# A change to a kernel

A Trainium2 kernel in raw Bass. Each change is traced through the code before it is run; then its result is given, and at the end why.

## The inputs

The reference program's inputs, by name, type and shape:

~~~text
x: float32 [8, 1024, 128]
adj: float32 [8, 1024, 1024]
nodemask: int32 [8, 1024]
L0_gnn_W_w: float32 [128, 128]
L0_gnn_W_b: float32 [128]
L0_gnn_a_w: float32 [256]
L0_gnn_a_b: float32 []
L1_gnn_Wr1: float32 [128, 128]
L1_gnn_Wx1: float32 [128, 128]
L1_gnn_b1: float32 [128]
L1_gnn_g1: float32 [128]
L1_gnn_be1: float32 [128]
L1_gnn_Wr2: float32 [128, 128]
L1_gnn_Wx2: float32 [128, 128]
L1_gnn_b2: float32 [128]
L1_gnn_g2: float32 [128]
L1_gnn_be2: float32 [128]
L1_gnn_Wr3: float32 [128, 128]
L1_gnn_Wx3: float32 [128, 128]
L1_gnn_b3: float32 [128]
L1_gnn_g3: float32 [128]
L1_gnn_be3: float32 [128]
L1_gnn_Wl: float32 [384, 128]
L1_gnn_bl: float32 [128]
L2_gnn_weight: float32 [128, 128]
L2_gnn_bias: float32 [128]
L3_gnn_U: float32 [128, 128]
~~~

## The kernel

This version passes the check below. Parts that the changes do not touch are left out, as marked.

~~~python
import itertools
from contextlib import ExitStack
import concourse.bass as bass
from concourse import mybir
ALU = mybir.AluOpType
ACT = mybir.ActivationFunctionType
F32 = mybir.dt.float32
BF16 = mybir.dt.bfloat16
F16 = mybir.dt.float16
I32 = mybir.dt.int32
F8 = mybir.dt.float8e5
U16 = mybir.dt.uint16
AX = mybir.AxisListType.X
P = 128
HALF = 512
LN_EPS = 1e-5
# ... lines 17 to 23 stand in the diff
ROWS_OF_LAYER = {1: [(g, jb) for g in (0, 1) for jb in range(8)], 2: [(g, jb) for g in (2, 3) for jb in range(8)]}
FLAG_MAX = 0x43000000
class Shapes:
    def __init__(self, x, adj):
        self.B, self.N, self.D = x.shape
        self.NB = self.N // P
        self.T = self.B * self.NB
        self.NH = self.N // HALF
        self.HB = HALF // P
        assert self.D == P and self.B % 2 == 0 and self.N % HALF == 0
def per_pair(engine, B, body):
    if B > 2:
        with engine.Fori(0, B // 2 - 1) as g:
            for parity in range(2):
                body(g * 2 + parity, parity, False)
    for parity in range(2):
        body(B - 2 + parity, parity, parity == 1)
def block_rows(tensor3, b, nb):
    g = tensor3[b] if isinstance(b, int) else tensor3[bass.ds(b, 1)].rearrange("o m n -> (o m) n")
    return g[nb * P:(nb + 1) * P, :]
def graph(tensor3, b):
    if isinstance(b, int):
        return tensor3[b].rearrange("(t p) n -> p t n", p=P)
    return tensor3[bass.ds(b, 1)].rearrange("o (t p) n -> p (o t) n", p=P)
def tiles(tensor, b, nb):
    return tensor[:, bass.ds(b * nb, nb)] if not isinstance(b, int) else tensor[:, b * nb:(b + 1) * nb]
def along_features(col, d):
    return col.unsqueeze(2).to_broadcast([P, col.shape[1], d])
def along_tiles(row, t):
    return row.unsqueeze(1).to_broadcast([P, t, row.shape[1]])
def norm_buffers(sb, sem, tag, NB):
    return dict(stat=sb(f"{tag}_stat", [P, 3, NB], F32), part=sb(f"{tag}_part", [P, NB, 6], F32), pair=sb(f"{tag}_pair", [P, NB, 2], F32),
                mean_ready=sem(f"{tag}_mean_ready"), std_ready=sem(f"{tag}_std_ready"), scale_ready=sem(f"{tag}_scale_ready"),
                passed=sem(f"{tag}_passed"))
def norm_mean(nc, dve, x, w):
    v = nc.vector
    for t in range(x.shape[1]):
        v.bn_stats(w["part"][:, t, :], x[:, t, :])
    dve.drain()
    for t in range(x.shape[1]):
        last = v.bn_aggr(w["pair"][:, t, :], w["part"][:, t, :])
    last.then_inc(w["mean_ready"], 1)
def norm_scale(nc, dve, w, b):
    s, v = w["stat"], nc.vector
    dve.wait_ge(w["std_ready"], b + 1)
    v.reciprocal(s[:, 1, :], s[:, 0, :])
    dve.drain()
    v.scalar_tensor_tensor(s[:, 2, :], s[:, 1, :], -1.0, w["pair"][:, :, 0], ALU.mult, ALU.mult).then_inc(w["scale_ready"], 1)
# ... lines 72 to 99 left out
    def sem(self, name):
        self.sems.append(self.nc.alloc_semaphore(f"{self.tag}_{name}"))
        return self.sems[-1]
# ... lines 103 to 117 left out
def attention_phase(nc, z, A, K):
    B, N, NB, D, T = z.B, z.N, z.NB, z.D, z.T
# ... lines 120 to 124 left out
    with Scope(nc, "att") as s:
# ... lines 126 to 166 left out
        with nc.Block() as block:
# ... lines 168 to 319 left out
            def _(dve):
# ... lines 321 to 343 left out
                def finish(i, k):
# ... lines 345 to 356 left out
                    for e in range(4):
                        xs = K["X"][:, tile + e, :]
                        last = v.scalar_tensor_tensor(xs, a[:, e // 2, e % 2, 0:D], q4[:, 2, e // 2, e % 2:e % 2 + 1], xs,
                                                      ALU.mult, ALU.add)
                    dve.drain().then_inc(sums_done, 1)
                dve.wait_ge(small_loaded, 16 * 5)
                for half in range(2):
                    last = v.tensor_copy(abc[:, half, :], acol[:, half:half + 1].to_broadcast([P, P]))
                last.then_inc(abc_ready, 1)
                mean(0)
                scale(0)
                dve.wait_ge(v_done, 1)
                v.tensor_copy(av[:], pv)
                v.tensor_copy(ac[:, 0:2], pc[:, 0:2])
                dve.drain()
                v.tensor_tensor(ac[:, 0:1], ac[:, 0:1], ab[:], ALU.add)
                dve.drain()
                score_sums(0)
                mean(1)
                scale(1)
                dve.wait_ge(shapes_ready, 1)
                v.tensor_copy(K["back8"][:, N - P:N], dstep[:], saturate=False)
                v.tensor_copy(K["fore8"][:, 0:P], dfore[:], saturate=False)
                v.tensor_scalar(K["minus8"][:], K["ident16"][:], -1.0, None, ALU.mult, saturate=False)
                v.tensor_copy(K["ident8"][:], K["ident16"][:], saturate=False)
                v.tensor_scalar(K["big8"][:], K["ident16"][:], 4096.0, None, ALU.mult, saturate=False)
                v.tensor_copy(K["low8"][:], dlow[:], saturate=False)
                for i in range(B):
                    bits(i, 0)
                    bits(i, 1)
                    if i + 1 < B:
                        score_sums(i + 1)
                    if i + 2 < B:
                        mean(i + 2)
                    bits(i, 2)
                    bits(i, 3)
                    finish(i, 0)
                    if i + 2 < B:
                        scale(i + 2)
                    finish(i, 1)
                    if i == 1:
                        dve.wait_ge(mask_loaded, 16)
                        v.tensor_copy(maskf, maski[:]).then_inc(mask_ready, 1)
                dve.wait_ge(mask_turned, 1)
                v.tensor_copy(K["mask"][:], pm)
                dve.drain()
                v.tensor_tensor(K["mask2"][:], K["mask"][:], K["mask"][:], ALU.mult)
# ... lines 404 to 410 stand in the diff
    by_vector = [4, 3, 2, 1] + [0] * (NB - 4)
    first, second, third = range(0, 3), range(3, 6), range(6, 8)
    def own_pieces(nb):
        return [(lo, min(lo + HALF, N)) for lo in range(nb * P, N, HALF)]
    def far_pieces(nb):
        f0 = (nb + 1) * P
        return [(lo, min(lo + HALF, N)) for lo in range(f0, N, HALF)]
    with Scope(nc, "rem") as s:
        cand = [s.sb(f"cand{i}", [P, B, 2 * P], F16) for i in range(2)]
        final = [s.sb(f"final{i}", [P, B, 2 * P], BF16) for i in range(2)]
        entry = [s.sb(f"entry{i}", [P, B, 2 * P], BF16) for i in range(2)]
        stays = s.sb("stays", [P, B, N], F8)
        stay_stored = [s.sem(f"stay_stored{b}") for b in range(B)]
        hit = s.sb("hit", [P, B, 2 * P], BF16)
        dist = [s.sb(f"dist{i}", [P, N], F16) for i in range(TF)]
        w = s.sb("w", [P, 19, B], F32)
# ... lines 427 to 433 stand in the diff
        shift = [s.sb(f"shift{i}", [P, B], F32) for i in range(2)]
        minus1, minus4096 = s.sb("minus1", [P, 1], F32), s.sb("minus4096", [P, 1], F32)
        moved = s.sb("moved", [P, B], BF16)
        flag = s.sb("flag", [1, 1], F32)
        flag_bits = flag[:].bitcast(I32)
        ring = [s.ps(f"ring{i}", [P, 2 * HALF]) for i in range(RING)]
        pl = s.ps("pl", [P, HALF // B, B])
        pk = s.ps("pk", [P, HALF // B, B])
        minus_ready, pl_clear = s.sem("minus_ready"), s.sem("pl_clear")
        ring_ready, ring_free, cand_ready = s.sem("ring_ready"), s.sem("ring_free"), s.sem("cand_ready")
        par_ready, hit_ready, lost_ready, moved_ready, flag_sum, flag_ready = (s.sem(n) for n in (
            "par_ready", "hit_ready", "lost_ready", "moved_ready", "flag_sum", "flag_ready"))
        spar, shit, slost = s.sem("slow_par"), s.sem("slow_hit"), s.sem("slow_lost")
        far_params, far_ready, far_stay, cur_ready, pl_summed = (s.sem(n) for n in (
            "far_params", "far_ready", "far_stay", "cur_ready", "pl_summed"))
        def of_block(name, nb):
            return K[name][:].rearrange("p (b t) -> p t b", t=NB)[:, nb, :]
        def column(name, nb, b):
            return K[name][:, b * NB + nb:b * NB + nb + 1]
        def current_number(nb, b):
            return sum(B - k for k in by_vector[:nb]) + b + 1
        def own_number(nb, b):
# ... lines 456 to 461 stand in the diff
            @block.sync
            def _(sp):
                for nb in range(NB - 1):
                    n0, f0 = nb * P, (nb + 1) * P
                    for b in range(B):
                        sp.wait_ge(far_stay, nb * B + b + 1)
                        sp.dma_start(T8[:, b, nb + 1:NB, n0:f0], stays[:, b, P:N - n0].rearrange("p (m n) -> p m n", n=P))\
                            .then_inc(stay_stored[b], 16)
                for b in range(B):
                    sp.wait_ge(stay_stored[b], 16 * (NB - 1))
            @block.tensor
            def _(pe):
                t = nc.tensor
                slot = itertools.count()
                def take():
                    q = next(slot)
                    if q >= RING:
                        pe.wait_ge(ring_free, q - RING + 1)
                    return ring[q % RING]
                def add(out, lhsT, rhs):
                    return t.matmul(out, lhsT, rhs, start=False, stop=True, skip_group_check=True)
                def codes(nb, c):
                    o = take()
                    n0 = nb * P
                    for e in range(4):
                        b = 4 * c + e
                        blocks = (list(range(nb + 1, NB)) if nb >= SPLIT else [nb + 1]) + [nb]
                        for mb in blocks:
                            k = P if mb == nb else wide(nb)
                            u0 = N - P if mb == nb else N - 2 * P if mb == nb + 1 else 0
                            t.matmul(o[:, e * 2 * P:e * 2 * P + k], T8[:, b, mb, n0:n0 + P], K["back8"][:, u0:u0 + k],
                                     start=(mb == blocks[0]), stop=False)
                        t.matmul(o[:, e * 2 * P:e * 2 * P + wide(nb)], K["big8"][:], T8[:, b, nb, n0:n0 + wide(nb)], start=False, stop=False)
                        mm = t.matmul(o[:, e * 2 * P:e * 2 * P + P], K["low8"][:], K["minus8"][:], start=False, stop=True)
                    mm.then_inc(ring_ready, 1)
                def row_counts(nb):
                    for b in range(B):
                        for mb in range(nb, NB if nb >= SPLIT else nb + 2):
                            add(pl[:, nb, b:b + 1], T8[:, b, mb, nb * P:(nb + 1) * P], K["ones8"][:, 0:1])
                def row_counts_beyond(nb):
                    for b in range(B):
                        for mb in range(nb + 2, NB):
                            add(beyond_counts(nb)[:, b:b + 1], T8[:, b, mb, nb * P:(nb + 1) * P], K["ones8"][:, 0:1])
                def near_counts(nb):
                    for b in range(B):
                        add(pl[:, nb + 1, b:b + 1], T8[:, b, nb, (nb + 1) * P:(nb + 2) * P], K["ones8"][:, 0:1])
                def far_codes(nb, graphs):
                    n0, f0 = nb * P, (nb + 1) * P
                    for b in graphs:
                        if f0 < N:
                            o = take()
                        for lo, hi in far_pieces(nb):
                            for mb in range(NB - 1, lo // P - 1, -1):
                                top = min(hi, (mb + 1) * P)
                                u0 = lo - mb * P + N - P
                                mm = t.matmul(o[:, lo - f0:top - f0], T8[:, b, mb, n0:n0 + P], K["back8"][:, u0:u0 + top - lo],
                                              start=(mb == NB - 1), stop=(mb == lo // P))
                        if f0 < N:
                            mm.then_inc(ring_ready, 1)
                def current(nb, graphs):
                    for b in graphs:
                        if b >= B - by_vector[nb]:
                            continue
                        pe.wait_ge(far_stay, nb * B + b + 1)
                        n0 = nb * P
                        o = take()
                        for lo, hi in own_pieces(nb):
                            t.matmul(o[:, lo - n0:hi - n0], K["ident8"][:], T8[:, b, nb, lo:hi], start=True, stop=False)
                            mm = t.matmul(o[:, lo - n0:hi - n0], K["ident8"][:], stays[:, b, lo - n0:hi - n0], start=False, stop=True)
                        mm.then_inc(ring_ready, 1)
                def far_counts(nb, graphs):
                    for b in graphs:
                        if b >= B - by_vector[nb]:
                            pe.wait_ge(own_ready, own_number(nb, b))
                        else:
                            pe.wait_ge(cur_ready, current_number(nb, b))
                        for jb in range(nb + 2, NB):
                            add(pl[:, jb, b:b + 1], T8[:, b, nb, jb * P:(jb + 1) * P], K["ones8"][:, 0:1])
                        if nb < LOW:
                            for jb in range(LOW, NB):
                                add(pl[:, NB + jb - LOW, b:b + 1], T8[:, b, nb, jb * P:(jb + 1) * P], K["ones8"][:, 0:1])
                def lost(nb, spans, par, hits, n, done):
                    i = nb % 2
                    pe.wait_ge(par, n)
                    for h in spans:
                        sl = slice(h * P, (h + 1) * P)
                        for b in range(B):
                            t.matmul(pk[:, h, b:b + 1], final[i][:, b, sl], ev[:, b:b + 1], start=(h == 0 and b == 0), stop=False,
                                     skip_group_check=True)
                            add(pk[:, h, b:b + 1], entry[i][:, b, sl], sp_[:, b:b + 1])
                    for g in range(2):
                        pe.wait_ge(hits, 2 * n - 1 + g)
                        for h in spans:
# ... lines 555 to 597 stand in the diff
                        pe.drain().then_inc(pl_summed, 1)
                        far_codes(nb, first)
                    pe.wait_ge(flag_ready, nb + 1)
                    go = pe.value_load(flag_bits, min_val=0, max_val=FLAG_MAX)
                    with pe.If(go > 0):
                        with pe.Fori(0, SLOW) as k:
                            lost(nb, spans, spar, shit, k + 1, slost)
            @block.scalar
            def _(act):
                a = nc.scalar
                slot = itertools.count()
                cast = itertools.count()
                def take():
                    q = next(slot)
                    act.wait_ge(ring_ready, q + 1)
                    return ring[q % RING]
                def codes(nb, c):
                    if nb < SPLIT:
                        act.wait_ge(bias_ready, nb + 1)
                    o = take()
                    if nb < SPLIT:
                        for e in range(4):
                            b = 4 * c + e
                            last = a.activation(cand[nb % 2][:, b, 0:wide(nb)], o[:, e * 2 * P:e * 2 * P + wide(nb)],
                                                ACT.Identity, bias=beyond[nb % 2][:, b:b + 1])
                        last.then_inc(cand_ready, 1)
                    else:
                        a.activation(cand[nb % 2][:, 4 * c:4 * c + 4, 0:wide(nb)], o[:].rearrange("p (e k) -> p e k", e=4)[:, :, 0:wide(nb)],
                                     ACT.Identity, bias=minus4096[:, 0:1]).then_inc(cand_ready, 1)
                    act.drain().then_inc(ring_free, 1)
                def distances(nb, graphs):
                    act.wait_ge(far_params, nb + 1)
                    for b in graphs:
                        n = next(cast)
                        d = dist[n % TF]
                        if n >= TF:
                            act.wait_ge(far_stay, n - TF + 1)
                        bias = shift[nb % 2][:, b:b + 1]
                        a.activation(d[:, 0:P], cand[nb % 2][:, b, 0:P], ACT.Abs, bias=bias)
                        if nb < NB - 1:
                            o = take()
                            a.activation(d[:, P:N - nb * P], o[:, 0:N - (nb + 1) * P], ACT.Abs, bias=bias)
                            act.drain().then_inc(ring_free, 1)
                        act.drain().then_inc(far_ready, 1)
                def current(nb, graphs):
                    for b in graphs:
                        if b >= B - by_vector[nb]:
                            continue
                        o = take()
                        a.activation(T8[:, b, nb, nb * P:N], o[:, 0:N - nb * P], ACT.Relu, bias=minus1[:, 0:1], saturate=False)
                        act.drain().then_inc(ring_free, 1)
                        act.sem_inc(cur_ready, 1)
                act.wait_ge(minus_ready, 1)
                norm_root(nc, act, K, row, 0)
                for c in range(B // 4):
                    codes(0, c)
                for nb in range(NB):
                    prev = nb - 1
# ... lines 656 to 670 stand in the diff
                norm_apply(nc, act, lambda t: K["X"][:, t, :], K["h"][:], row, 0, first_h)
                distances(NB - 1, range(B))
            @block.vector
            def _(dve):
                v = nc.vector
                num, near, fhh, dn, two, od, c1, base, half, kprev, u, e1, e2, s1, a1, b1, b2, lim10, lim2 = (w[:, i] for i in range(19))
                v.memset(minus1[:], -1.0)
                v.memset(minus4096[:], -4096.0).then_inc(minus_ready, 1)
                v.memset(pl[:], 0.0).then_inc(pl_clear, 1)
                def limits(nb):
                    ok = of_block("maskok", nb)
                    v.tensor_scalar(y16[:], base, 0.5, INT16 - 0.25, ALU.mult, ALU.add)
                    v.scalar_tensor_tensor(dn, base, DENSE_ROW, ok, ALU.is_gt, ALU.mult)
                    v.scalar_tensor_tensor(two, base, 2.0, ok, ALU.is_ge, ALU.mult)
                    v.tensor_scalar(half, base, 0.5, INT16 - 0.25, ALU.mult, ALU.add)
                    v.scalar_tensor_tensor(lim10, base, -DENSE_ROW, ok, ALU.add, ALU.mult)
                    v.scalar_tensor_tensor(lim2, base, -1.0, ok, ALU.add, ALU.mult)
                    dve.drain()
                def parameters(k, ready, last):
                    count = base
                    if k is not None:
                        v.scalar_tensor_tensor(y16[:], k, -0.5, half, ALU.mult, ALU.add)
                        v.tensor_tensor(dn, k, lim10, ALU.is_lt)
                        v.tensor_tensor(two, k, lim2, ALU.is_lt)
                        v.tensor_tensor(num, base, k, ALU.subtract)
                        dve.drain()
                        count = num
                    v.scalar_tensor_tensor(od, y16[:], -2.0, count, ALU.mult, ALU.add)
                    v.scalar_tensor_tensor(c1, y16[:], 1.0, dn, ALU.add, ALU.mult)
                    v.tensor_tensor(sp_[:], two, dn, ALU.subtract)
                    if last:
                        v.tensor_scalar(fhh, y16[:], -INT16, 0.5, ALU.add, ALU.mult)
                    dve.drain()
                    v.scalar_tensor_tensor(ev[:], od, 0.5 - 2.0 * INT16, dn, ALU.is_lt, ALU.mult).then_inc(ready, 1)
                def hits(nb, k, done):
                    for b in range(B):
                        last = v.tensor_scalar(hit[:, b, 0:k], cand[nb % 2][:, b, 0:k], 1.0, c1[:, b:b + 1], ALU.add, ALU.is_equal)
                        if b % 4 == 3:
                            last.then_inc(done, 1)
                def far_parameters(nb, flagged):
                    v.tensor_tensor(u, ev[:], fhh, ALU.mult)
                    v.scalar_tensor_tensor(e1, sp_[:], 31744.0, dn, ALU.mult, ALU.add)
                    v.scalar_tensor_tensor(e2, sp_[:], 32769.0, dn, ALU.mult, ALU.add)
                    v.scalar_tensor_tensor(a1, num, 2048.0, dn, ALU.add, ALU.mult)
                    v.scalar_tensor_tensor(b1, sp_[:], 31744.0, c1, ALU.mult, ALU.add)
                    dve.drain()
                    v.tensor_tensor(near, e1, c1, ALU.subtract)
                    v.scalar_tensor_tensor(of_block("kd", nb), e2, -1.0, u, ALU.add, ALU.add)
                    v.tensor_tensor(b2, b1, u, ALU.subtract)
                    if not flagged:
                        dve.wait_ge(flag_sum, nb + 1)
                        v.tensor_reduce(flag[:], pk[0:1, 2, :], AX, ALU.max)
                        dve.drain().then_inc(flag_ready, 1)
                    dve.drain()
                    v.tensor_tensor(shift[nb % 2][:], near, u, ALU.add)
                    v.tensor_tensor(of_block("kb", nb), b2, a1, ALU.subtract)
                    if nb + 1 < SPLIT:
                        v.scalar_tensor_tensor(s1, pk[:, 1, :], 4096.0, beyond[(nb + 1) % 2][:], ALU.subtract, ALU.subtract)
                    else:
                        v.tensor_copy(s1, pk[:, 1, :])
                    dve.drain()
                def candidates(nb, h):
                    gs, i, k = slice(h * B // 2, (h + 1) * B // 2), nb % 2, wide(nb)
                    dve.wait_ge(cand_ready, 2 * nb + h + 1)
                    v.tensor_scalar(final[i][:, gs, 0:k], cand[i][:, gs, 0:k], 1024.0, None, ALU.is_equal)
                    v.tensor_scalar(entry[i][:, gs, 0:k], cand[i][:, gs, 0:k], 1024.0, None, ALU.is_ge)
                    dve.drain()
                def staying(nb, graphs):
                    n0 = nb * P
                    for b in graphs:
                        n = nb * B + b
                        d = dist[n % TF]
                        dve.wait_ge(far_ready, n + 1)
                        if nb < NB - 1:
                            if nb > 0:
                                dve.wait_ge(stay_stored[b], 16 * nb)
                                if b < B - by_vector[nb - 1]:
                                    dve.wait_ge(cur_ready, current_number(nb - 1, b))
                            if b >= B - by_vector[nb]:
                                rest = T8[:, b, nb, n0:N]
                                v.scalar_tensor_tensor(rest, d[:, 0:N - n0], column("kd", nb, b), rest, ALU.not_equal, ALU.mult,
                                                       saturate=False).then_inc(own_ready, 1)
                            v.tensor_scalar(stays[:, b, 0:N - n0], d[:, 0:N - n0], column("kd", nb, b), None,
                                            ALU.not_equal, saturate=False).then_inc(far_stay, 1)
                        else:
# ... lines 756 to 764 stand in the diff
                for nb in range(NB):
                    prev = nb - 1
                    more = nb < NB - 1
                    dve.wait_ge(pl_summed, nb + 1)
                    if nb > 0:
# ... lines 770 to 792 stand in the diff
                    with dve.If(go > 0):
                        with dve.Fori(0, SLOW) as k:
                            parameters(pk[:, 0, :], spar, True)
                            hits(nb, wide(nb), shit)
                            dve.wait_ge(slost, k + 1)
                        dve.drain()
                        far_parameters(nb, True)
                        for sm in (spar, shit, slost):
                            dve.sem_clear(sm)
                    dve.drain().then_inc(far_params, 1)
                high = K["kb"][:].rearrange("p (b t) -> p t b", t=NB)[:, LOW:NB, :]
                v.tensor_tensor(K["kbhigh"][:], high, lowcount[:], ALU.add)
                staying(NB - 1, range(B))
def turned(T8, b):
    return T8[:, b, 0:4, :].rearrange("p a n -> p (a n)").bitcast(F32)
def row_slot(T8, g, jb):
    return T8[:, 2 * g + jb // 4, 4 + jb % 4, :]
def fuse_phase(nc, z, A, K, scratch):
    B, N, NB, NH, HB, D = z.B, z.N, z.NB, z.NH, z.HB, z.D
    pieces = [(nb, hf * HALF, min((hf + 1) * HALF, (nb + 1) * P)) for nb in range(NB) for hf in range(NH)
              if hf * HALF < (nb + 1) * P]
    low0 = [sum((i + 1) * P for i in range(j)) for j in range(NB + 1)]
    NR, NM = 2, 2
    NC, CB = NB // 2, 2
    NP, NW = len(pieces), NB * NH
    ZW, AW = D + 1, 170
    T8 = K["T8"]
    adjT = K["adj"]
    with Scope(nc, "fuse") as s:
        low = s.sb("low", [P, low0[NB]], BF16)
        dist = [s.sb(f"dist{i}", [P, HALF], F16) for i in range(NR)]
        h = K["h"]
        hT = s.sb("hT", [P, N], F32)
        zz = s.sb("z", [P, NB, ZW], F32)
        o = [s.sb(f"o{i}", [P, NB, D], F32) for i in range(2)]
        junk = s.sb("junk", [P, NB, D], BF16)
        nrm = s.sb("nrm", [P, 5, NB], F32)
        prime = s.sb("prime", [P, 1], F32)
        w = norm_buffers(s.sb, s.sem, "n", NB)
        prank = [s.ps(f"prank{i}", [P, HALF]) for i in range(NR)]
        pmask = [s.ps(f"pmask{i}", [P, HALF]) for i in range(NM)]
        misc = s.ps("misc", [P, HALF])
        miscv = misc[:].rearrange("p (t d) -> p t d", d=D)
        acc = s.ps("acc", [P, 3, HALF])
        accv = acc[:, :, 0:3 * AW].rearrange("p k (e w) -> p k e w", w=AW)
        chunk_loaded = [[s.sem(f"chunk_loaded{i}_{c}") for c in range(NC)] for i in range(2)]
        stored = [s.sem(f"stored{c}") for c in range(NC)]
        rank_ready, dist_ready, dist_done, low_ready = (s.sem(n) for n in ("rank_ready", "dist_ready", "dist_done", "low_ready"))
# ... lines 841 to 865 left out
        with nc.Block() as block:
# ... lines 867 to 987 left out
            def _(act):
# ... lines 989 to 991 left out
                def distances(b, nb):
                    for q in of_block(nb):
                        _, lo, hi = pieces[q]
                        n = b * NP + q
                        act.wait_ge(rank_ready, n + 1)
                        if n >= NR:
                            act.wait_ge(dist_done, n - NR + 1)
                        tile = b * NB + nb
                        bias = K["kb"][:, tile:tile + 1] if lo == 0 else K["kbhigh"][:, nb - NB // 2, b:b + 1]
                        a.activation(dist[n % NR][:, 0:hi - lo], prank[n % NR][:, 0:hi - lo], ACT.Abs, bias=bias)
                        act.drain().then_inc(dist_ready, 1)
# ... lines 1003 to 1027 left out
                distances(0, 0)
                side_copy("turn_h", 0, 0)
                distances(0, 1)
                side_copy("turn_h", 0, 1)
                distances(0, 2)
                distances(0, 3)
                side_copy("z", 0, 0)
                for nb in range(4, NB):
                    distances(0, nb)
                for b in range(B + 1):
                    for st in range(NB):
                        if b + 1 < B:
                            distances(b + 1, st)
# ... lines 1041 to 1148 left out
def layer_phase(nc, z, A, K, scratch, layer, seq, follow):
    B, N, NB, NH, HB, D = z.B, z.N, z.NB, z.NH, z.HB, z.D
# ... lines 1151 to 1157 left out
    with Scope(nc, f"lay{layer}") as s:
# ... lines 1159 to 1183 left out
        with nc.Block() as block:
# ... lines 1185 to 1323 left out
            def _(dve):
# ... lines 1325 to 1369 left out
                def beside(i):
                    for half in range(2):
                        projected(i, half)
                    for half in range(2):
                        into_x(i, half)
                    if i + 1 < B:
                        entry(i + 1)
                batch_columns(nc, dve, K, w, layer - 1)
                entry(0)
                beside(0)
                for i in range(B + 1):
# ... lines 1381 to 1386 left out
                    else:
# ... lines 1388 to 1395 left out
                        if i + 1 < B:
                            beside(i + 1)
# ... lines 1398 to 1402 left out
def gcn_phase(nc, z, A, K, first_loaded):
    B, N, NB, NH, HB, D = z.B, z.N, z.NB, z.NH, z.HB, z.D
    with Scope(nc, "gcn") as s:
# ... lines 1406 to 1428 left out
        with nc.Block() as block:
# ... lines 1430 to 1530 left out
            def _(dve):
                v = nc.vector
                def self_loops(b):
                    adjacency_there(dve, b)
                    for jb in range(NB):
                        own = adjT[b % 2][:, jb, jb * P:(jb + 1) * P]
                        last = v.tensor_tensor(own, own, K["ident"][:], ALU.add)
# ... lines 1538 to 1622 left out
    B, N, NB, NH, HB, D = z.B, z.N, z.NB, z.NH, z.HB, z.D
# ... lines 1624 to 1763 left out
def build_program(nc, A, out):
    z = Shapes(A["x"], A["adj_rows"])
    B, N, D, T = z.B, z.N, z.D, z.T
    scratch = {"keptT": nc.dram_tensor("keptT", (B, N, N), F32, kind="Internal").ap()}
    with ExitStack() as ctx:
# ... lines 1769 to 1789 left out
        with ExitStack() as codes:
            resident("ones8", [P, 4], F8, codes)
            resident("ident8", [P, P], F8, codes)
            resident("low8", [P, P], F8, codes)
            resident("big8", [P, P], F8, codes)
            resident("back8", [P, N], F8, codes)
# ... lines 1796 to 1831 left out
~~~

## The check

Each version is built for the chip and then run in the instruction-level simulator with its race detector on. The run must end, and the outputs must be finite and agree with the reference within bounds. A version can fail by a data race, a semaphore race, a deadlock, NaN or inf, wrong values, a read of memory that it has not written, or a refusal by the build. The simulator fills memory that was never written with NaN and refuses most reads of bytes that still belong to an earlier tile.

## Change 1, to the kernel above

~~~diff
--- before.py
+++ after.py
@@ -17,7 +17,7 @@
 BN_EPS = 1e-5
 NORM_EPS = 1e-12
 DENSE_ROW = 10.0
-FAST_ROUNDS = 4
+FAST_ROUNDS = (2, 4, 4, 3, 3, 4, 4, 3)
 INT16 = 1024.0
 (V_B1, V_B2, V_B3, V_BL, V_BIAS2) = range(5)
 NVEC = 5
@@ -404,7 +404,7 @@
                 v.tensor_scalar(K["maskok"][:], K["mask"][:], 0.0, None, ALU.not_equal)
 def removal_phase(nc, z, A, K):
     B, N, NB = z.B, z.N, z.NB
-    R, SLOW, RING, TF = FAST_ROUNDS, P, 3, 5
+    SLOW, RING, TF = P, 3, 5
     T8 = K["T8"]
     SPLIT = 4
     LOW = NB // 2
@@ -427,7 +427,7 @@
         y16 = s.sb("y16", [P, B], F16)
         lowcount = s.sb("lowcount", [P, LOW, B], F32)
         beyond = [s.sb(f"beyond{i}", [P, B], F32) for i in range(2)]
-        bias_ready, own_ready = s.sem("bias_ready"), s.sem("own_ready")
+        bias_ready, own_ready, beyond_counted = s.sem("bias_ready"), s.sem("own_ready"), s.sem("beyond_counted")
         row = norm_buffers(s.sb, s.sem, "n", NB)
         first_h = s.sem("first_h")
         ev, sp_ = s.sb("ev", [P, B], BF16), s.sb("sparse", [P, B], BF16)
@@ -456,6 +456,10 @@
             return sum(by_vector[:nb]) + b - (B - by_vector[nb]) + 1
         def beyond_counts(nb):
             return pl[:, 16 + nb, :]
+        def rounds_up_to(nb, k):
+            return sum(FAST_ROUNDS[:nb]) + k + 1
+        def few(nb):
+            return FAST_ROUNDS[nb] < 4
         def wide(nb):
             return 2 * P if nb < NB - 1 else P
         with nc.Block() as block:
@@ -555,43 +559,57 @@
                             for b in range(4 * g, 4 * g + 4):
                                 mm = add(pk[:, h, b:b + 1], hit[:, b, h * P:(h + 1) * P], K["ones16"][:, 0:1])
                     mm.then_inc(done, 1)
+                def beside(nb, j):
+                    prev, more = nb - 1, nb < NB - 1
+                    if j == 0:
+                        if more:
+                            near_counts(nb)
+                            row_counts(nb + 1)
+                        if nb + 2 < SPLIT:
+                            row_counts_beyond(nb + 2)
+                        if nb > 0:
+                            far_codes(prev, second)
+                            far_codes(prev, third)
+                    if j == 1:
+                        if more and nb > 0:
+                            codes(nb + 1, 0)
+                            if few(nb):
+                                codes(nb + 1, 1)
+                        if nb > 0:
+                            current(prev, first)
+                    if j == 2:
+                        if more and not few(nb):
+                            codes(nb + 1, 1)
+                        if nb > 0:
+                            current(prev, second)
+                            far_counts(prev, first)
+                    if j == 3:
+                        if nb > 0:
+                            current(prev, third)
+                            far_counts(prev, second)
                 pe.wait_ge(pl_clear, 1)
                 row_counts_beyond(0)
+                pe.drain().then_inc(beyond_counted, 1)
+                for c in range(B // 4):
+                    codes(0, c)
+                pe.wait_ge(bias_ready, 1)
                 row_counts(0)
                 row_counts_beyond(1)
                 pe.drain().then_inc(pl_summed, 1)
                 for c in range(B // 4):
-                    codes(0, c)
+                    codes(1, c)
                 for nb in range(NB):
                     prev = nb - 1
                     more = nb < NB - 1
                     spans = range(2) if more else range(1)
-                    for k in range(R):
-                        lost(nb, spans if k == R - 1 else range(1), par_ready, hit_ready, nb * R + k + 1, lost_ready)
-                        if k == 0:
-                            if more:
-                                near_counts(nb)
-                                row_counts(nb + 1)
-                            if nb + 2 < SPLIT:
-                                row_counts_beyond(nb + 2)
-                            if nb > 0:
-                                far_codes(prev, second)
-                                current(prev, first)
-                        if k == 1:
-                            if more:
-                                codes(nb + 1, 0)
-                            if nb > 0:
-                                far_codes(prev, third)
-                                current(prev, second)
-                                far_counts(prev, first)
-                        if k == 2:
-                            if more:
-                                codes(nb + 1, 1)
-                            if nb > 0:
-                                current(prev, third)
-                                far_counts(prev, second)
+                    for k in range(FAST_ROUNDS[nb]):
+                        final_round = k == FAST_ROUNDS[nb] - 1
+                        lost(nb, spans if final_round else range(1), par_ready, hit_ready, rounds_up_to(nb, k), lost_ready)
+                        for j in range(k, 3 if final_round else k + 1):
+                            beside(nb, j)
                     pe.wait_ge(moved_ready, nb + 1)
                     add(pk[0:1, 2, :], K["ones16"][:, 0:1], moved[:]).then_inc(flag_sum, 1)
+                    beside(nb, 3)
                     if nb > 0:
                         far_counts(prev, third)
                     if more:
@@ -656,15 +674,17 @@
                     more = nb < NB - 1
                     if nb > 0:
                         distances(prev, second)
-                        current(prev, first)
+                        distances(prev, third)
                     if more:
                         codes(nb + 1, 0)
+                        if few(nb):
+                            codes(nb + 1, 1)
                     if nb > 0:
-                        distances(prev, third)
-                        current(prev, second)
-                    if more:
+                        current(prev, first)
+                    if more and not few(nb):
                         codes(nb + 1, 1)
                     if nb > 0:
+                        current(prev, second)
                         current(prev, third)
                     if more:
                         distances(nb, first)
@@ -756,9 +776,11 @@
                             diag = T8[:, b, nb, n0:N]
                             v.scalar_tensor_tensor(diag, d[:, 0:P], column("kd", nb, b), diag, ALU.not_equal, ALU.mult, saturate=False)\
                                 .then_inc(far_stay, 1)
-                dve.wait_ge(pl_summed, 1)
+                dve.wait_ge(beyond_counted, 1)
                 v.tensor_scalar(beyond[0][:], beyond_counts(0), -4096.0, None, ALU.add).then_inc(bias_ready, 1)
                 norm_mean(nc, dve, K["X"][:, 0:NB, :], row)
+                dve.wait_ge(pl_summed, 1)
+                v.tensor_scalar(beyond[1][:], beyond_counts(1), -4096.0, None, ALU.add).then_inc(bias_ready, 1)
                 norm_scale(nc, dve, row, 0)
                 for h in range(2):
                     candidates(0, h)
@@ -770,23 +792,24 @@
                         v.tensor_tensor(base, pl[:, nb, :], s1, ALU.subtract)
                     else:
                         v.scalar_tensor_tensor(base, pl[:, 0, :], 4096.0, beyond[0][:], ALU.add, ALU.add)
-                    if nb + 1 < SPLIT:
+                    if 0 < nb and nb + 1 < SPLIT:
                         v.tensor_scalar(beyond[(nb + 1) % 2][:], beyond_counts(nb + 1), -4096.0, None, ALU.add).then_inc(bias_ready, 1)
                     if nb == LOW + 1:
                         v.tensor_copy(lowcount[:], pl[:, NB:NB + LOW, :])
                     dve.drain()
                     limits(nb)
-                    for k in range(R):
-                        if k == R - 1:
+                    for k in range(FAST_ROUNDS[nb]):
+                        final_round = k == FAST_ROUNDS[nb] - 1
+                        if final_round:
                             v.tensor_copy(kprev, pk[:, 0, :])
-                        parameters(pk[:, 0, :] if k else None, par_ready, k == R - 1)
-                        hits(nb, wide(nb) if k == R - 1 else P, hit_ready)
+                        parameters(pk[:, 0, :] if k else None, par_ready, final_round)
+                        hits(nb, wide(nb) if final_round else P, hit_ready)
                         if nb > 0 and k < 3:
                             staying(prev, (first, second, third)[k])
-                        if k == R - 1 and more:
+                        if final_round and more:
                             candidates(nb + 1, 0)
                             candidates(nb + 1, 1)
-                        dve.wait_ge(lost_ready, nb * R + k + 1)
+                        dve.wait_ge(lost_ready, rounds_up_to(nb, k))
                     v.tensor_tensor(moved[:], pk[:, 0, :], kprev, ALU.not_equal).then_inc(moved_ready, 1)
                     far_parameters(nb, False)
                     go = dve.value_load(flag_bits, min_val=0, max_val=FLAG_MAX)
~~~

### Trace

1. Hunks, in the diff's order.
- `FAST_ROUNDS` becomes an 8-entry tuple, `R` goes, and the semaphore `beyond_counted` is added.
- `rounds_up_to` and `few` are added.
- PE: `beside(nb, j)` replaces the inline work. The prologue issues `codes(0)`, waits for `bias_ready`, runs `row_counts(0)`, then issues `codes(1)`. This touches `ring`, `pl`, `pk`, `T8`.
- ACT: the order of `distances`, `codes` and `current` changes.
- DVE prologue: `beyond[0]` is gated by `beyond_counted`, and `beyond[1]` is written before the loop.
- DVE loop: per-block round counts, and the `beyond` update only for `0 < nb`.
The constants give B = 8 and NB = 8, from `third = range(6, 8)` and the tuple length. `ring` is 3 × 2 banks and `pl` and `pk` are one each, so 8 banks as before.

2. Are the round counters consistent? The sums before each block are 0, 2, 6, 10, 13, 16, 20, 24, and the total is 27. Each round calls `parameters` once (`par_ready` +1), `hits` once (`hit_ready` +2, at b = 3 and b = 7) and `lost` once (`lost_ready` +1). Block 0: n = 1, 2. Block 3, k = 2: n = 13, so PE waits for `hit_ready` 25 and 26. Block 7, k = 2: n = 27, waits 53 and 54. Both engines use `rounds_up_to`, so they agree.

3. Does a block with few rounds lose work? `staying(prev, ...[k])` needs k = 0, 1, 2. Only block 0 has two rounds, and there `nb > 0` is false. Blocks 3, 4 and 7 have three. On PE, `range(k, 3 if final_round else k + 1)` gives j = 0, then 1 and 2 for block 0; 0, 1, 2 for three rounds; 0, 1, 2 and an empty range for four. `beside(nb, 3)` follows once. Every j runs exactly once.

4. Does the ring order agree between PE and ACT? Both start with codes(0,0), codes(0,1), codes(1,0), codes(1,1): ACT takes the last two at nb = 0. PE in block 0 then issues no codes, since j = 1 needs `nb > 0` and j = 2 needs `not few(nb)`. Then far(0, first) on both.
Block 1, PE: far(0) b = 3..7, codes(2,0), current(0) b = 0,1,2, codes(2,1), current b = 3, far(1, first). ACT: distances second and third, codes(2,0), current first, codes(2,1), current second and third, distances first. Same order.
Block 3, PE: far(2) second and third, codes(4,0), codes(4,1), current first, second, third; ACT is the same through `if few(nb)`.
Block 7 has only far(6) and current(6) in the same order; neither side takes a slot for `distances(7)`. The orders match throughout.

5. Who supplies `bias_ready`? DVE raises it to 1 (`beyond[0]`), 2 (`beyond[1]`), then at nb = 1 to 3 and nb = 2 to 4. ACT's `codes(nb)` waits for nb+1 only when nb < 4. The total of 4 is enough. Is `beyond[0]` overwritten at nb = 1 while ACT reads it? `candidates(0, h)` waited for `cand_ready` 1 and 2, incremented by ACT's last readers. For `beyond[1]` at nb = 2, `candidates(1, h)` in block 0 waited for 3 and 4. `far_parameters(0)` still reads `beyond[1]`, written long before with drains between.

6. Can PE write `pl` while DVE reads it? The Trainium skill's PSUM page says two engines on one bank and quadrant collide even at different columns. The first read, `beyond_counts(0)`, follows `beyond_counted`, which sits on a PE drain. PE then issues only ring matmuls until `pe.wait_ge(bias_ready, 1)`, and that increment is on the reading instruction itself. `row_counts(0)` and `row_counts_beyond(1)` come after it. The second read (`beyond_counts(1)`) and `base` follow `pl_summed` 1; after that PE issues `codes(1)` into `ring`, and `near_counts(0)` only after `lost` has waited for `par_ready` 1. That increment comes after `dve.drain()` in `limits` and `parameters`. Middle trip nb = 2: the read of `beyond_counts(3)` lies between `pl_summed` 3 and `par_ready` 7. At nb = 5 the `lowcount` copy has the same fence. `beside(nb, 3)` writes `pl` after `flag_sum` is issued, while DVE touches only `pk`. The bank stays single-owner.

7. Does the prologue hang? DVE's wait for `pl_summed` 1 now stands before `norm_scale`. PE reaches it through slots 0 and 1 (no ring wait) and `bias_ready` 1. ACT may sit in `norm_root`; its body is left out, but the mean is signalled before DVE's new wait, and PE needs no ACT until slot 3, which waits for `ring_free` 1. No cycle there.

8. Does moving all of `distances(prev)` ahead of `codes(nb + 1, 0)` deadlock? With TF = 5, n = 8·prev+b waits for `far_stay` 8·prev+b−4. For b = 7 that is 8·prev+3, reached by `staying(prev, first)` in round 0. That staying needs `far_ready` of b = 0..2 from the previous ACT trip, and `cur_ready` of prev−1, which ACT finished earlier in order. PE at j = 0 issues far b = 7 after the slot of b = 4 is free, whose distance needs only 8·prev. `codes(nb+1,0)` needs b = 5 freed, needing `far_stay` 8·prev+1, available since DVE has passed round 0. So PE, ACT and DVE advance.

9. Does DVE's last round hang in `candidates(nb + 1, 1)`? With four rounds, PE issues `codes(nb+1,1)` at j = 2, after round 2, and ACT reaches it after `current(prev, first)`, whose `far_stay` values are from round 0. With three rounds, PE issues it at j = 1 and ACT takes it before any `current`, so nothing needs round 2. Block 0 uses the prologue's codes. `far_counts(prev, third)` needs `own_ready` or `cur_ready` of b = 6, 7, from staying in k = 2 and, for `cur_ready`, `current` in `beside(nb, 3)`, all earlier. These waits can all be met.

10. Buffer reuse. `cand[(nb+1)%2]` is rewritten by ACT after all its own `distances(prev)`, which waited for `far_params`, after DVE's last `hits(prev)`. `final` and `entry` are rewritten after `lost_ready` (or `slost`) of block nb−1. `stays[b]` waits for `stay_stored` and `cur_ready`. `far_codes(prev, third)`, now earlier, reads columns prev of rows above prev; the DMA that overwrites them follows `far_stay`, after `far_ready`, after that very ring slot. `codes(1)` reads rows 1 and 2, which nothing has rewritten yet. `shift[nb % 2]` is rewritten after `staying(nb-2, third)` saw `far_ready`.

11. Do fewer rounds give wrong values? `kprev` holds `pk[:, 0, :]` before the last round, and `moved` compares the two. Any difference raises `flag`, and 128 slow rounds run, then `far_parameters(nb, True)`. With two rounds `num` is set at k = 1, and the last round uses both spans. A result not yet fixed is therefore repaired, only slower. The slow loop uses its own semaphores, cleared after `slost`, independent of the tuple. Other uses of `FAST_ROUNDS` in left-out lines cannot be seen; the removal phase is printed whole and no `R` remains in it.

12. Weighing: no fault was followed to a failure. The riskiest new access is the early read of `beyond_counts(0)` beside PE's `pl` writes, closed by `pe.wait_ge(bias_ready, 1)`. Next is the ring order under `few`, which matches on both engines. The forecast is a pass.

Verdict before the run: it passes the check (chance of passing: 88 in 100).

### Result

The version passed the check.

## Why change 1 passed

A near version failed with a data race:

~~~text
PsumBankConflict: PSUM bank conflict (core 0): PE WRITE(rem_pl) and the earlier DVE READ(rem_pl) both use PSUM bank 6, partitions 0-31, and nothing orders them: the earlier instruction is DVE instruction #443 and engine PE is only synchronized with DVE instructions through #442.
[cut]
~~~

From that version to this one:

~~~diff
--- before.py
+++ after.py
@@ -593,4 +593,5 @@
                 for c in range(B // 4):
                     codes(0, c)
+                pe.wait_ge(bias_ready, 1)
                 row_counts(0)
                 row_counts_beyond(1)
~~~

The easiest place to break is the PSUM bank that holds `pl`. The change lets DVE read `beyond_counts(0)` as soon as `beyond_counted` is raised, while PE still has `row_counts(0)` and `row_counts_beyond(1)` to add into `pl`. Those writes use other columns: indices 0 and 17 of `pl`'s middle axis against index 16, eight columns each. The Trainium skill's PSUM page gives the deciding rule: two engines may not touch one bank and quadrant at once, whatever the address.

`pe.wait_ge(bias_ready, 1)` keeps it right. DVE's reading `v.tensor_scalar(beyond[0][:], ...)` carries the first `bias_ready` increment, so PE's next `pl` write follows that read.

The near version lacks only this line. Its message names a PE write and an earlier DVE read of `rem_pl` in bank 6, partitions 0-31, with PE synchronized only through DVE #442. Instruction #443 is likely that `tensor_scalar`, and the PE write likely the first matmul of `row_counts(0)`.

In the kernel before the change, the same read waited for `pl_summed` 1. After that increment PE wrote only `ring` until `lost` met `par_ready` 1, so no extra wait was needed.

The second early read, `beyond_counts(1)`, still has that older fence. By the same page, the unguarded pair could raise `PSUM_COLLISION` on a chip (not run).

The trace in hindsight. Step 6 decided it: it set the early `beyond_counts(0)` read against PE's following `pl` writes and closed the pair with `pe.wait_ge(bias_ready, 1)`, the one line that the near version lacks. Recounted: the prefix sums 0, 2, 6, 10, 13, 16, 20, 24 and 27, waits 25, 26, 53 and 54, `par_ready` 7 for block 2, and four `bias_ready` increments. The pass settles, for the simulated run, the doubts over ring order under `few`, the moved `distances` calls and the shorter round counts. Step 7 touched the unprinted `norm_root` body. Step 11 noted that left-out lines might use `FAST_ROUNDS`, and did not rest on them.

To carry over. When a change lets VectorE read one part of a PSUM bank before TensorE has finished adding to other columns of it, check for a TensorE wait, met only once that read is complete, ahead of the next write to the bank and quadrant.
